# A change to a kernel

A Trainium2 kernel in raw Bass. Each change is traced through the code before it is run; then its result is given, and at the end why.

## The inputs

From the reference program:

~~~python
kernel_name = 'mk_conv_preact_d1_conv_nchw128_r4_7ad01b'
~~~

The reference program's inputs, by name, type and shape:

~~~text
x: float32 [32, 32, 110, 110]
L0_conv_conv_w: float32 [1, 32, 7, 7]
L0_conv_conv_b: float32 [1]
L0_conv_bn_g: float32 [1]
L0_conv_bn_b: float32 [1]
L0_conv_bn_m: float32 [1]
L0_conv_bn_v: float32 [1]
L0_conv_w_qkv: float32 [96, 32]
L0_conv_b_qkv: float32 [96]
L0_conv_w_o: float32 [32, 32]
L0_conv_b_o: float32 [32]
L0_conv_ln1_g: float32 [32]
L0_conv_ln1_b: float32 [32]
L0_conv_w1: float32 [64, 32]
L0_conv_b1: float32 [64]
L0_conv_w2: float32 [32, 64]
L0_conv_b2: float32 [32]
L0_conv_ln2_g: float32 [32]
L0_conv_ln2_b: float32 [32]
~~~

## The kernel

This version passes the check below. Parts that the changes do not touch are left out, as marked.

~~~python
import concourse.bass as bass
from concourse import mybir
from contextlib import ExitStack
def preact_conv_token_attention(
    nc, x, conv_w, conv_b, bn_g, bn_b, bn_m, bn_v, w_qkvT, b_qkv, w_oT, b_o, ln1_g, ln1_b,
    w1T, b1, w2T, b2, ln2_g, ln2_b, pos, const, out,
):
    f32, bf16, fp16, u32 = mybir.dt.float32, mybir.dt.bfloat16, mybir.dt.float16, mybir.dt.uint32
    ALU, ACT, AX = mybir.AluOpType, mybir.ActivationFunctionType, mybir.AxisListType.X
    B, C, H, _ = x.shape
    HW = H * H
    NB = 128 // C
    G = B // NB
    NH, HD = 8, C // 8
    K, HALF = 192, 96
    KS, DIL = 7, 5
    U = 30
# ... lines 18 to 26 left out
    TOPK_STEPS = 25
# ... lines 28 to 33 left out
    with ctx:
        def sb(name, shape, dt=f32):
            return ctx.enter_context(nc.sbuf_tensor(name, shape, dt))
# ... lines 37 to 39 left out
        def raised(name, per=1, step=1):
            s = ctx.enter_context(nc.semaphore(name))
            counted[s.name] = per, step
            return s
        def upto(s, g, k=None):
            per, step = counted[s.name]
            return step * (per * g + (per if k is None else k + 1))
        NCONST = const.shape[1]
        cst = sb("cst", [128, NCONST])
        at = [0]
# ... lines 50 to 58 left out
        iota_k = take(H, K)
        slot_col = take(HALF, 2)
# ... lines 61 to 66 left out
        bones = sb("bones", [128, 128], bf16)
        zrow = sb("zrow", [H, H])
        w_conv = sb("w_conv", [128, 8, 128])
        w_small = sb("w_small", [128, KS, KS])
        wq = sb("wq", [128, 128])
        wk = sb("wk", [128, 128])
        wv = sb("wv", [128, 128])
        wo = sb("wo", [128, 128])
        w1 = sb("w1", [128, 2, 128])
        w2 = sb("w2", [128, 64])
        qk_bias = sb("qk_bias", [128, 2])
# ... lines 78 to 84 stand in the diff
        imp_b = sb("imp_b", [128, 2 * IW], bf16)
        wgt = sb("wgt", [128, 2, 4 * H])
        res = sb("res", [128, RING * H])
        stats = sb("stats", [128, 28, 6])
        mom = sb("mom", [128, G * NB, 6])
        cvr = sb("cvr", [KS * OUT_T, 2, CW])
        y7 = sb("y7", [H, NB, KS, H])
        yy = sb("yy", [H, NB, H])
# ... lines 93 to 99 stand in the diff
        tb = sb("tb", [H, NB])
        gt = sb("gt", [H, NB, H], bf16)
        eq_cg = sb("eq_cg", [H, 2, NB, H], bf16)
        eq, cg = eq_cg[:, 0], eq_cg[:, 1]
        ce = sb("ce", [H, NB, H])
        tot = sb("tot", [H, 8])
        off = sb("off", [H, 16])
        startend = sb("startend", [H, 2 * NB])
        cs = sb("cs", [H, NB, 112], bf16)
        hot_a = eq_cg[:].rearrange("p a b j -> p (a b j)")[:, 0:NB * K].rearrange("p (b k) -> p b k", k=K)
        hot = sb("hot", [H, NB, K], bf16)
        im = ce
        parts = sb("parts", [H, 3, NB, H], bf16)
        col = sb("col", [HALF, 8])
# ... lines 114 to 119 left out
        tok_t = sb("tok_t", [128, K])
        q_t = sb("q_t", [128, K])
        k_b = sb("k_b", [128, NB, K])
        vpad = sb("vpad", [HALF, 2, NB * NH + 3, 8])
        qm = sb("qm", [128, NH, K])
        pr = sb("pr", [128, 2, 6, K])
        least = sb("least", [128, 2, 2])
        pt = sb("pt", [HALF, 2, 2, 6 * 128])
        o_t = sb("o_t", [128, K])
        rden = sb("rden", [HALF, 2, 4])
        o_tok = sb("o_tok", [HALF, 2, NB, C])
        act_t = sb("act_t", [128, K])
        hid = sb("hid", [128, 2, K])
# ... lines 133 to 139 left out
        tr = pb("tr", [128, 512])
# ... lines 141 to 144 left out
        COUNT, OFFS, TOTS, THR = 440, 468, 476, 484
# ... lines 146 to 158 left out
        rstd_ok = raised("rstd_ok", NB)
        xn_ok = raised("xn_ok", 3 * NB)
        conv_ok = raised("conv_ok", 16)
        cv_cp = raised("cv_cp", 16)
        cv_w = [raised(f"cv_w{i}", NB, 16) for i in range(2)]
        y7_in = [raised(f"y7_in{b}", 1, 32) for b in range(NB)]
        y_ok = raised("y_ok", NB)
        gelu_ok = raised("gelu_ok")
        imp_ok = raised("imp_ok", 2)
        imp_w = raised("imp_w", 1, 16)
        flat_in = raised("flat_in", 1, 16)
# ... lines 170 to 175 stand in the diff
        tot_ok = raised("tot_ok")
        off_ok = raised("off_ok")
        hot_ok = raised("hot_ok")
        pick_ok = raised("pick_ok")
        pick_rd = raised("pick_rd")
        im_ok = raised("im_ok")
        part_ok = raised("part_ok")
        parts_w = raised("parts_w", 1, 16)
        idx_ok = raised("idx_ok")
        tok_in = raised("tok_in", 1, 24 * 16)
        diag_ok = raised("diag_ok")
# ... lines 187 to 209 left out
        t1_cp = raised("t1_cp")
        h_ok = raised("h_ok")
        h_cp = raised("h_cp")
        ff_ok = raised("ff_ok")
        v2_ok = raised("v2_ok")
        t2_ok = raised("t2_ok")
        scat = raised("scat", 1, 8 * 16)
        rt_in = [raised(f"rt_in{i}", 1, 16) for i in range(RT)]
        ib_in = [raised(f"ib_in{i}", 2, 48) for i in range(2)]
        pad_w = raised("pad_w", 1, 64)
        rt_tr = raised("rt_tr", U)
        ib_ok = raised("ib_ok", U)
        wgt_ok = raised("wgt_ok", U)
        res_ok = raised("res_ok", U)
        fin_ok = raised("fin_ok", U)
        out_w = [raised(f"out_w{i}", 1, 64) for i in range(4)]
        own = {e: ctx.enter_context(nc.semaphore(f"own_{e}")) for e in ("dve", "act", "pool")}
        block = ctx.enter_context(nc.Block())
        LOAD, INTO, MOMENTS, NORMAL = -21, -11, -5, (-3, -2, -1)
        TAPS, SUM, GELU, IMP_OUT, FLAT = (10, 17, 25, 31), (15, 23, 28, 33), 34, 36, 38
        SEARCH, IMP_IN = 40, 58
        MASKS, SCANS, RANKS, HOT, PICK, INDEX = 65, 66, 68, 70, 72, 72
        GATHER, GATHERS = 74, (3, 3, 3, 3, 3, 3, 3, 3)
        REST, SPLIT, PARTS_OUT = 75, (83, 84, 85), 88
        EMBED, PROJECT, SCORES = 82, 86, 87
        MIX, NORM, FEED, NORM2 = SCORES + 27, SCORES + 28, SCORES + 31, SCORES + 34
        SCATTER, BACK = SCORES + 36, SCORES + 42
        IMPB = (BACK - 3, BACK + 1, BACK + 9, BACK + 16)
        SLOTS = range(INTO, U * G + BACK + 2)
        TWO_BANKS = next(g for g in range(G + 1) if U * g + BACK > U * (G - 1) + INTO + U - 1)
        def back_bank(g, u):
            return xb if g >= TWO_BANKS and u % 2 else tr
        def at(slot, first, n=1):
            g, k = (slot - first) // U, (slot - first) % U
            return [(g, k)] if k < n and 0 <= g < G else []
# ... lines 245 to 248 left out
        for v, at0 in enumerate((0, 5, 10, 17)):
            for d, ks in enumerate(((0,), (1,), (2,), (3,), (4, 5))):
# ... lines 251 to 253 left out
                value_at[at0 + 5 + d] = (2 * v + d // 2, d % 2)
        rounds = [[] for _ in range(U)]
        round_end = {}
        for b in range(NB):
            for r in range(4):
                slot = BASE[b] + 2 * r
                if 2 * r + 1 < TALL[b]:
                    rounds[slot].append((4 * b + r, 0, 2))
                    rounds[slot + 1].append((4 * b + r, 2, 4))
                    round_end[slot + 1] = 4 * b + r
                else:
                    rounds[slot].append((4 * b + r, 0, 2))
                    rounds[slot].append((4 * b + r, 2, 4))
                    round_end[slot] = 4 * b + r
        def spans(u):
            parts = []
            for r in range(4 * u, 4 * u + 4):
                if parts and parts[-1][0] == r // RQ:
                    parts[-1][2] += H
                else:
                    parts.append([r // RQ, H * (r - 4 * u), H])
            return parts
        loads = [0]
        x_rows = x.rearrange("m c (q r) j -> m c q (r j)", r=5)
        out_rows = out.rearrange("m c (q r) j -> m c q (r j)", r=5)
        def bands(image, s, first, last):
            return image[:, 4 * first + s:min(4 * last, H // 5):4, :]
        def load_x(eng, m, s):
# ... lines 282 to 287 left out
        def _(sp):
# ... lines 289 to 298 left out
            for b in range(NB):
                q = slice(C * b, C * b + C)
                for n, w in enumerate((wq, wk, wv)):
# ... lines 302 to 309 left out
            for n, v in enumerate((b_qkv[2 * C:3 * C], b_o, ln1_g, ln1_b, b2, ln2_g, ln2_b)):
                load(rep[:, n], v.rearrange("(o p c) -> o p c", o=1, p=1).broadcast_to([HALF, NB, C]))
            for n, v in enumerate((conv_b, bn_g, bn_b, bn_m, bn_v)):
# ... lines 313 to 329 left out
                sp.dma_start(rt[:, n % RT, :], table_jn[g][:, 512 * u:512 * u + 512]).then_inc(rt_in[n % RT], 16)
            def imp_parts_in(g, b):
                if b == 0:
                    sp.wait_ge(pad_w, upto(pad_w, 0))
                    sp.wait_ge(parts_w, upto(parts_w, g))
                if b >= 2:
                    sp.wait_ge(ib_ok, upto(ib_ok, g, (RQ * (b - 1) - 1) // 4))
                elif g:
                    sp.wait_ge(ib_ok, upto(ib_ok, g - 1, (RQ * (b + 3) - 1) // 4))
                for q in range(3):
                    sp.dma_start(imp_b[4 * q:4 * q + 4, IW * (b % 2):IW * (b % 2) + IW].rearrange("s (k r) -> s k r", r=BW),
                                 parts_dram[g, q, b].rearrange("(k s r) j -> s k (r j)", s=4, r=5)).then_inc(ib_in[b % 2], 16)
            def out_store(g, o):
                n = 12 * g + o
                sp.wait_ge(fin_ok, upto(fin_ok, g, (10 * o + 9) // 4))
                for s in range(4):
                    dst = bands(out_rows[NB * g + o // 3], s, 2 * (o % 3), 2 * (o % 3) + 2)
                    sp.dma_start(dst, res[C * s:C * s + C, 10 * H * (n % 4):10 * H * (n % 4) + dst.shape[1] * BW
                                          ].rearrange("p (q r) -> p q r", r=BW)).then_inc(out_w[n % 4], 16)
            def round_out(g, r):
                b, q = r // 4, r // 2 % 2
                sp.wait_ge(cv_cp, upto(cv_cp, g, r))
                if g:
                    sp.wait_ge(y7_in[b], upto(y7_in[b], g - 1))
                sp.dma_start(conv_rows[2 * b + q, 0:KS * OUT_T * CW].rearrange("(p x) -> p x", x=CW), cvr[:, q, :]
                             ).then_inc(cv_w[q], 16)
            def taps_in(g, b):
                for q in range(2):
                    sp.wait_ge(cv_w[q], upto(cv_w[q], g, b))
# ... lines 359 to 386 left out
            for s in SLOTS:
# ... lines 388 to 393 left out
                for g, n in at(s, BACK - 2, 2):
                    for u in range(4 * n, min(4 * n + 4, RT)):
                        back_in(g, u)
                for g, n in at(s, BACK + 1, U - RT):
# ... lines 398 to 406 left out
                for g, n in at(s, BACK + 2, U):
# ... lines 408 to 422 left out
        def _(pe):
            mm = nc.tensor.matmul
            def unit_in(g, u):
# ... lines 426 to 432 left out
                elif g:
# ... lines 434 to 436 left out
                bank = tr if g == 0 and u % 2 else xb
# ... lines 438 to 441 left out
            def conv_part(g, r, first, last_z):
                b, q, half = r // 4, r // 2 % 2, r % 2
                m = NB * g + b
                if first == 0:
                    if r:
                        pe.wait_ge(cv_cp, upto(cv_cp, g, r - 1))
                    elif g:
# ... lines 449 to 459 left out
            def count(g, k):
                for value in backed[-1:]:
                    pe.wait_ge(res_ok, value)
                pe.wait_ge(cnt_ok, upto(cnt_ok, g, k))
                mm(tr[:, COUNT + k:COUNT + k + 1], blk[:], cnt[:], start=True, stop=True).then_inc(cnt_sum, 1)
                searched.append(upto(small_rd, g, k))
            def unit_back(g, u):
                n = U * g + u
                bank = back_bank(g, u)
                if bank is tr:
                    for value in backed[-1:]:
                        pe.wait_ge(res_ok, value)
                    for value in searched[-1:]:
                        pe.wait_ge(small_rd, value)
                    backed.append(upto(res_ok, g, u))
                else:
                    pe.wait_ge(xt_cp, upto(xt_cp, G - 1))
                    for value in backed_xb[-1:]:
                        pe.wait_ge(res_ok, value)
                    backed_xb.append(upto(res_ok, g, u))
                pe.wait_ge(rt_in[n % RT], upto(rt_in[n % RT], n // RT))
                for r in range(4):
                    last = nc.tensor.transpose(bank[:, H * r:H * r + H], rt[0:H, n % RT, 128 * r:128 * r + 128], ident[0:H, 0:H])
                last.then_inc(rt_tr, 1)
            def spread(g, u):
# ... lines 485 to 489 left out
                elif g:
# ... lines 491 to 493 left out
            def thresholds(g):
                for value in backed[-1:]:
                    pe.wait_ge(res_ok, value)
                searched.append(upto(small_rd, g, TOPK_STEPS))
                pe.wait_ge(tsel_ok, upto(tsel_ok, g))
                mm(tr[0:H, THR:THR + NB], ones[:, 0:H], tsel[:], start=True, stop=True).then_inc(tb_ok, 1)
            def offsets(g):
                for value in backed[-1:]:
                    pe.wait_ge(res_ok, value)
                searched.append(upto(small_rd, g))
                pe.wait_ge(tot_ok, upto(tot_ok, g))
                mm(tr[0:H, OFFS:OFFS + 8], tri, tot[:], start=True, stop=True)
                mm(tr[0:H, TOTS:TOTS + 8], ones[0:H, 0:H], tot[:], start=True, stop=True).then_inc(off_ok, 1)
# ... lines 507 to 530 left out
            def project(g):
# ... lines 532 to 539 left out
                mm(sc[:, 0, 0:K], wq[:], tok_t[:], start=True, stop=True)
                mm(sc[:, 1, 0:K], wk[:], tok_t[:], start=True, stop=True)
# ... lines 542 to 545 left out
            def scores(g, k):
# ... lines 547 to 549 left out
                if b == 0:
                    pe.wait_ge(qm_ok, upto(qm_ok, g, (256 * m + 255) // (2 * K)))
# ... lines 552 to 555 left out
                for t in range(2):
                    last = mm(sc[:, k % 2, K * t:K * t + K], queries[:, 256 * m + 128 * t:256 * m + 128 * t + 128],
# ... lines 558 to 570 left out
            def values(g, unit):
# ... lines 572 to 578 left out
                for kh in range(2):
                    for q in range(4):
                        h = NH * b + 4 * hh + q
                        last = mm(ms[32 * q:32 * q + 32, 0:K], vpad[:, kh, h:h + 4, :].rearrange("p h d -> p (h d)"),
                                  pt[:, unit % 2, kh, K * q:K * q + K], start=kh == 0, stop=kh == 1, skip_group_check=True)
# ... lines 584 to 613 left out
            def feed_in(g):
# ... lines 615 to 618 left out
                for pair in range(2):
                    last = mm(sc[:, 1, K * pair:K * pair + K], w1[:, pair, :], act_t[:], start=True, stop=True)
# ... lines 621 to 630 left out
            for s in SLOTS:
# ... lines 632 to 640 left out
                for g, n in at(s, BACK, U):
                    unit_back(g, n)
# ... lines 643 to 648 left out
                for g, n in at(s, BACK - 1, U):
# ... lines 650 to 674 left out
                for g, n in at(s, SEARCH, TOPK_STEPS):
                    count(g, n)
# ... lines 677 to 687 left out
        def _(act):
            mine = [0]
            A = nc.scalar.activation
            def link(ins):
                mine[0] += 1
                ins.then_inc(own["act"], 1)
                act.wait_ge(own["act"], mine[0])
            def unit_in(g, u):
# ... lines 696 to 701 left out
                bank = tr if g == 0 and u % 2 else xb
                nc.scalar.copy(xt[0:H, n % 4, :], bank[0:H, :]).then_inc(xt_cp, 1)
            def quadrants(g, b):
                act.wait_ge(stat_ok, upto(stat_ok, g, b))
                nc.scalar.copy(stats[0:C, 8:16, :], stats[C:2 * C, 0:8, :])
                nc.scalar.copy(stats[0:C, 16:22, :], stats[2 * C:3 * C, 0:6, :])
                nc.scalar.copy(stats[0:C, 22:28, :], stats[3 * C:4 * C, 0:6, :]).then_inc(stat_cp, 1)
            def round_copy(g, r):
                b, q, half = r // 4, r // 2 % 2, r % 2
                act.wait_ge(conv_ok, upto(conv_ok, g, r))
                if half == 0 and (g or b):
# ... lines 713 to 718 stand in the diff
                       scale=bn[:, 5:6], bias=bn[:, 6:7]))
                A(ge[:], ge[:], ACT.Exp, scale=-1.0).then_inc(gelu_ok, 1)
            def unit_back(g, u):
                n = U * g + u
                act.wait_ge(ib_ok, upto(ib_ok, g, u))
                if n >= 2:
                    act.wait_ge(res_ok, upto(res_ok, 0, n - 2))
                for b, at0, w in spans(u):
                    last = A(wgt[:, n % 2, at0:at0 + w], ib[:, at0:at0 + w], ACT.Identity, scale=mom[:, NB * g + b, 2:3],
                             bias=eps_col[:, 1:2])
                last.then_inc(wgt_ok, 1)
            def embed(g):
                act.wait_ge(tokt_ok, upto(tokt_ok, g))
                nc.scalar.copy(tok_t[:], pp[:, 0:K]).then_inc(tokt_cp, 1)
            def project(g):
# ... lines 734 to 737 left out
                A(q_t[:], sc[:, 0, 0:K], ACT.Identity, scale=-HD ** -0.5, bias=qk_bias[:, 0:1]).then_inc(qk_cp, 1)
                for b in range(NB):
                    rows = slice(C * b, C * b + C)
                    last = A(k_b[rows, b, :], sc[rows, 1, 0:K], ACT.Identity, bias=qk_bias[rows, 1:2])
                last.then_inc(qk_cp, 1)
            def exps(g, k):
# ... lines 744 to 747 left out
                elif m == 0 and g:
                    act.wait_ge(pt_tr, upto(pt_tr, g - 1))
                for t in range(2):
                    last = A(pr[:, unit % 2, 2 * m + t, :], sc[:, k % 2, K * t:K * t + K], ACT.Exp,
                             scale=-1.0, bias=least[:, k % 2, t:t + 1])
                last.then_inc(e_ok, 1)
            def turn(g, k):
# ... lines 755 to 758 left out
                elif m == 0 and g:
# ... lines 760 to 762 left out
            def values(g, unit):
# ... lines 764 to 766 left out
                elif g:
                    act.wait_ge(ot_tr, upto(ot_tr, g - 1))
                nc.scalar.copy(o_t[:], ms[:, 0:K]).then_inc(ot_cp, 1)
            def mix(g):
                act.wait_ge(oa_tr, upto(oa_tr, g))
                nc.scalar.copy(act_t[:], ms[:, 256:256 + K]).then_inc(oa_cp, 1)
            def feed(g):
                act.wait_ge(t1_tr, upto(t1_tr, g))
                nc.scalar.copy(act_t[:], ms[:, 256:256 + K]).then_inc(t1_cp, 1)
            def feed_in(g):
                act.wait_ge(h_ok, upto(h_ok, g))
                A(hid[:].rearrange("p a q -> p (a q)"), sc[:, 1, 0:2 * K], ACT.Relu, bias=b1_col[:]).then_inc(h_cp, 1)
            def finish(g, u):
                act.wait_ge(res_ok, upto(res_ok, g, u))
                first = 4 * H * ((U * g + u) % (RING // 4))
                for b, at0, w in spans(u):
                    v = res[:, first + at0:first + at0 + w]
                    last = A(v, v, ACT.Identity, bias=mom[:, NB * g + b, 0:1])
                last.then_inc(fin_ok, 1)
            for m in range(1, XI):
                for s in range(4):
                    load_x(act, m, s)
            quadrants(0, 0)
            for s in SLOTS:
                if s == 24:
                    act.wait_ge(ready, 16 * NL)
                    link(nc.scalar.mul(qk_bias[:, 0:1], qk_bias[:, 0:1], -HD ** -0.5))
                for g, n in at(s, SCORES + 1, U):
                    for k in score_at.get(n, []):
                        exps(g, k)
                for g, n in at(s, INTO, U):
                    unit_in(g, n)
                for g, b, n in images(s, MOMENTS):
                    if g or b:
                        quadrants(g, b)
                for g, n in at(s, SCORES, U):
                    for k in turn_at.get(n, [])[0:1]:
                        turn(g, k)
# ... lines 805 to 811 stand in the diff
                        turn(g, k)
                for g, n in at(s, SCORES, U):
                    if n in value_at and value_at[n][1] == 0:
                        values(g, value_at[n][0])
                for g, n in at(s, 0, U):
                    if n in round_end:
                        round_copy(g, round_end[n])
                for g, n in at(s, MIX):
                    mix(g)
                for g, n in at(s, FEED):
                    feed(g)
                for g, n in at(s, FEED + 1):
                    feed_in(g)
                for g, n in at(s, EMBED + 3):
                    embed(g)
                for g, n in at(s, PROJECT):
# ... lines 828 to 833 stand in the diff
            mine = [0]
            def link(ins):
                mine[0] += 1
                ins.then_inc(own["pool"], 1)
                pool.wait_ge(own["pool"], mine[0])
            def normalise(g, b, part):
                m = NB * g + b
                if part == 0:
                    pool.wait_ge(var_ok, upto(var_ok, g, b))
                    link(gp.tensor_tensor(mom[0:C, m, 2:3], mom[0:C, m, 4:5], eps_col[0:C, 0:1], ALU.pow))
                    for q in range(1, NB):
# ... lines 845 to 850 left out
                gp.tensor_scalar(v, v, mom[:, m, 3:4], mom[:, m, 2:3], ALU.add, ALU.mult).then_inc(xn_ok, 1)
            def split(g, n):
# ... lines 853 to 856 left out
                if n < 2:
                    link(gp.tensor_copy(parts[:, n], im[:]))
                    link(gp.tensor_tensor(im[:], im[:], parts[:, n], ALU.subtract))
# ... lines 860 to 875 left out
            def masked(g, pair):
                if pair == 0:
                    pool.wait_ge(qk_cp, upto(qk_cp, g, 0))
                    if g:
                        pool.wait_ge(s_ok, upto(s_ok, g - 1))
                for h in range(2 * pair, 2 * pair + 2):
                    last = gp.tensor_scalar(qm[:, h, :], q_t[:], head_mask[:, h:h + 1], 1.0, ALU.mult, ALU.mult)
                last.then_inc(qm_ok, 1)
            def finish(g, u):
                pool.wait_ge(res_ok, upto(res_ok, g, u))
                first = 4 * H * ((U * g + u) % (RING // 4))
                for b, at0, w in spans(u):
                    v = res[:, first + at0:first + at0 + w]
                    last = gp.tensor_scalar(v, v, 1.0, mom[:, NB * g + b, 0:1], ALU.mult, ALU.add)
                last.then_inc(fin_ok, 1)
            def norm_last(gain, shift, out_v):
                lo, hi = out_v[:, 0:NB], out_v[:, NB:2 * NB]
                link(gp.tensor_tensor(rs[:, 2, :], rs[:, 1, :], power_in, ALU.pow))
                link(gp.tensor_tensor(out_v[:], out_v[:], rs[:, 2, :].unsqueeze(2).to_broadcast([HALF, 8, C]), ALU.mult))
                gp.tensor_tensor(lo, lo, rep[:, gain], ALU.mult)
                link(gp.tensor_tensor(hi, hi, rep[:, gain], ALU.mult))
                gp.tensor_tensor(lo, lo, rep[:, shift], ALU.add)
                return gp.tensor_tensor(hi, hi, rep[:, shift], ALU.add)
            def scatter(g, part):
                pool.wait_ge(t2_ok, upto(t2_ok, g))
                for k in range(2 * part, 2 * part + 2):
                    gp.indirect_dma_start(table[g], bass.IndirectOffsetOnAxis(ap=idx[:, g % 2, 0, k:k + 1], axis=0),
                                          rb[:, k, :], None).then_inc(scat, 16)
            power_in = eps_col[0:HALF, 0:1].broadcast_to([HALF, 8])
            for s in SLOTS:
# ... lines 906 to 911 stand in the diff
                for g, n in at(s, NORM + 1):
                    pool.wait_ge(v1_ok, upto(v1_ok, g))
                    norm_last(2, 3, ra).then_inc(t1_ok, 1)
                for g, n in at(s, NORM2 + 1):
                    pool.wait_ge(v2_ok, upto(v2_ok, g))
                    link(norm_last(5, 6, rb))
                    gp.tensor_tensor(rb[:], rb[:], tok_x[:, g % 2], ALU.add).then_inc(t2_ok, 1)
                for g, n in at(s, GATHER, len(GATHERS)):
                    for k in range(sum(GATHERS[:n]), sum(GATHERS[:n + 1])):
                        gather(g, k)
                for g, n in at(s, SCATTER, 4):
# ... lines 923 to 930 left out
        def _(dve):
            v = nc.vector
            mine = [0]
            def post(ins):
                mine[0] += 1
                ins.then_inc(own["dve"], 1)
            def sync():
                dve.wait_ge(own["dve"], mine[0])
            def link(ins):
                post(ins)
                sync()
            CHUNKS = (0, 460, 918, 1376, 1834, 2292, 2750, 3026, 3300)
            def piece(m, n):
# ... lines 944 to 947 left out
                ins = v.bn_stats(stats[0:p, n, :], X[0:p, m % XI, lo:hi])
                if n == 7:
                    ins.then_inc(stat_ok, 1)
                else:
                    post(ins)
            def moments(m):
                dve.wait_ge(stat_cp, upto(stat_cp, m // NB, m % NB))
                link(v.bn_aggr(mom[0:C, m, 0:2], stats[0:C].rearrange("p a b -> p (a b)")))
                post(v.tensor_scalar(mom[0:C, m, 3:4], mom[0:C, m, 0:1], -1.0, None, ALU.mult))
                v.tensor_scalar(mom[0:C, m, 4:5], mom[0:C, m, 1:2], EPS, None, ALU.add).then_inc(var_ok, 1)
            def count(g, k):
# ... lines 959 to 973 stand in the diff
                    link(v.tensor_tensor(th[:, 3:4], th[:, 1:2], th[:, 2:3], ALU.add))
            def find_first(g):
                v.tensor_scalar(tsel[:], first_chunk, th[:, 3:4], None, ALU.mult).then_inc(tsel_ok, 1)
            def find_masks(g):
                dve.wait_ge(tb_ok, upto(tb_ok, g))
                v.tensor_copy(tb[:], tr[0:H, THR:THR + NB]).then_inc(small_rd, 1)
                dve.wait_ge(small_rd, upto(small_rd, g, TOPK_STEPS))
                dve.wait_ge(imp_in, upto(imp_in, g))
                if g:
                    dve.wait_ge(part_ok, upto(part_ok, g - 1))
                level = tb[:].unsqueeze(2).to_broadcast([H, NB, H])
                post(v.tensor_tensor(gt[:], imp[:], level, ALU.is_gt))
                post(v.tensor_tensor(eq, imp[:], level, ALU.is_equal))
            def find_greater(g):
                sync()
                for b in range(NB):
                    post(v.tensor_tensor_scan(cg[:, b], gt[:, b], zrow[:], 0.0, ALU.add, ALU.add))
            def find_equal(g):
                sync()
                for b in range(NB):
                    post(v.tensor_tensor_scan(ce[:, b], eq[:, b], zrow[:], 0.0, ALU.add, ALU.add))
                sync()
                link(v.tensor_copy(tot[:, 0:NB], cg[:, :, H - 1]))
                v.tensor_copy(tot[:, NB:2 * NB], ce[:, :, H - 1]).then_inc(tot_ok, 1)
            def find_ranks(g):
                dve.wait_ge(off_ok, upto(off_ok, g))
                post(v.tensor_copy(off[:, 0:8], tr[0:H, OFFS:OFFS + 8]))
                v.tensor_scalar(off[:, 8:12], tr[0:H, TOTS:TOTS + 4], -1.0, float(K), ALU.mult, ALU.add).then_inc(small_rd, 1)
                dve.wait_ge(small_rd, upto(small_rd, g))
                for b in range(NB):
                    post(v.tensor_scalar(ce[:, b], ce[:, b], off[:, 4 + b:5 + b], off[:, 8 + b:9 + b], ALU.add, ALU.min))
                post(v.tensor_tensor(off[:, 12:16], off[:, 4:8], off[:, 8:12], ALU.min))
            def find_places(g):
                sync()
                for b in range(NB):
                    post(v.scalar_tensor_tensor(cs[:, b, 0:H], cg[:, b], off[:, b:b + 1], ce[:, b], op0=ALU.add, op1=ALU.add))
                post(v.tensor_tensor(startend[:, 0:NB], off[:, 0:4], off[:, 12:16], ALU.add))
                sync()
                post(v.tensor_copy(startend[:, NB:2 * NB], cs[:, :, H - 1]))
            def find_hot(g, half):
# ... lines 1014 to 1017 left out
                for b in two:
                    post(v.tensor_scalar(hot_a[:, b], iota_k, startend[:, b:b + 1], None, ALU.is_ge))
                sync()
                for b in two:
                    ins = v.scalar_tensor_tensor(hot[:, b], iota_k, startend[:, NB + b:NB + b + 1], hot_a[:, b],
                                                 op0=ALU.is_lt, op1=ALU.mult)
                    if b < NB - 1:
                        post(ins)
                    else:
                        ins.then_inc(hot_ok, 1)
            def find_rest(g):
                post(v.tensor_tensor(gt[:, :, 1:H], cs[:, :, 1:H], cs[:, :, 0:H - 1], ALU.subtract))
                post(v.tensor_tensor(gt[:, :, 0], cs[:, :, 0], startend[:, 0:NB], ALU.subtract))
                sync()
                v.scalar_tensor_tensor(im[:].rearrange("p b j -> p (b j)"), gt[:].rearrange("p b j -> p (b j)"), 0.5,
                                       imp[:].rearrange("p b j -> p (b j)"), op0=ALU.is_lt, op1=ALU.mult).then_inc(im_ok, 1)
            def find_index(g, half):
                dve.wait_ge(pick_ok, upto(pick_ok, g))
                ranks = sc[0:HALF, half, 0:448].rearrange("p (b j) -> p b j", j=112)
                below = junk[0:HALF].rearrange("p (b j) -> p b j", j=H)
                sync()
                link(v.tensor_scalar(below, ranks[:, :, 0:H], slot_col[:, half:half + 1], None, ALU.is_le))
                post(v.reduce_sum(col[:, NB * half:NB * half + NB], below, AX))
                sync()
                if half == 0:
                    return
                for half in range(2):
                    ks = slice(NB * half, NB * half + NB)
                    ranks = sc[0:HALF, half, 0:448].rearrange("p (b j) -> p b j", j=112)
                    post(v.scalar_tensor_tensor(pixf[:, 2, ks], ranks[:, :, 110], float(H), col[:, ks], op0=ALU.mult, op1=ALU.add))
                    last = v.scalar_tensor_tensor(pixf[:, 0, ks], col[:, ks], 480.0, ranks[:, :, 111], op0=ALU.mult, op1=ALU.add)
                    if half == 0:
                        post(last)
                last.then_inc(pick_rd, 1)
                dve.wait_ge(pick_rd, upto(pick_rd, g))
                sync()
                post(v.tensor_tensor(pixf[:, 0], pixf[:, 0], tab_base, ALU.add))
                post(v.tensor_tensor(pixf[:, 1], pixf[:, 2], imp_base, ALU.add))
# ... lines 1056 to 1059 left out
            def importance_sum(g, b):
                dve.wait_ge(y7_in[b], upto(y7_in[b], g))
                v.reduce_sum(yy[:, b], y7[:, b].rearrange("p k j -> p j k"), AX).then_inc(y_ok, 1)
            def importance(g, n):
# ... lines 1064 to 1066 left out
                link(v.tensor_scalar(yy[:, b], ge[:, b], 1.0, None, ALU.add))
                v.reciprocal(ge[:, b], yy[:, b]).then_inc(imp_ok, 1)
            def diagonals(g):
                eye = ident[0:C, 0:C].unsqueeze(1).to_broadcast([C, NB, C])
                for half, kind in enumerate((0, 2)):
                    last = v.tensor_tensor(diag[:, 128 * half:128 * half + 128].rearrange("p (b c) -> p b c", c=C), eye,
                                           mom[0:C, NB * g:NB * g + NB, kind].unsqueeze(2).to_broadcast([C, NB, C]), ALU.mult)
                    if half == 0:
                        post(last)
                last.then_inc(diag_ok, 1)
            def embed(g):
# ... lines 1078 to 1082 left out
                for half in range(2):
                    ks = slice(NB * half, NB * half + NB)
                    post(v.tensor_tensor(tok[:, ks], tok_x[:, g % 2, ks], m, ALU.subtract))
                sync()
                for half in range(2):
                    ks = slice(NB * half, NB * half + NB)
                    post(v.tensor_tensor(tok[:, ks], tok[:, ks], r, ALU.mult))
                sync()
                link(v.tensor_tensor(tok[:], tok[:], tok_imp[:].unsqueeze(2).to_broadcast([HALF, 8, C]), ALU.mult))
                v.tensor_tensor(tok[:], tok[:], tok_pos[:], ALU.add).then_inc(tok_ok, 1)
            def value_rows(g):
                dve.wait_ge(qkv_ok, upto(qkv_ok, g))
                for half in range(2):
                    last = v.tensor_tensor(vpad[:, half, 0:NB * NH, 0:HD],
                                           ms[0:HALF, 128 * half:128 * half + 128].rearrange("p (h d) -> p h d", d=HD),
                                           rep[:, 0].rearrange("p b (h d) -> p (b h) d", d=HD), ALU.add)
                    if half == 0:
                        post(last)
                last.then_inc(v_cp, 1)
            def least_of(g, k):
# ... lines 1103 to 1105 left out
                elif g:
                    dve.wait_ge(e_ok, upto(e_ok, g - 1))
                v.tensor_reduce(least[:, k % 2], sc[:, k % 2, 0:2 * K].rearrange("p (h q) -> p h q", q=K),
                                AX, ALU.min).then_inc(least_ok, 1)
            def values(g, unit):
# ... lines 1111 to 1113 left out
                link(v.reciprocal(rden[:], o[:, :, :, HD]))
# ... lines 1115 to 1117 left out
            def norm_first(y, bias, res_in, out_v):
                for half in range(2):
                    post(v.tensor_tensor(out_v[:, halves[half]], y[:, halves[half]], rep[:, bias], ALU.add))
                sync()
                link(v.tensor_tensor(out_v[:], out_v[:], res_in[:], ALU.add))
                link(v.reduce_sum(rs[:, 0, :], out_v[:], AX))
                link(v.tensor_scalar(rs[:, 0, :], rs[:, 0, :], 1.0 / C, None, ALU.mult))
                link(v.tensor_tensor(out_v[:], out_v[:], rs[:, 0, :].unsqueeze(2).to_broadcast([HALF, 8, C]), ALU.subtract))
                link(v.tensor_tensor(sq[:], out_v[:], out_v[:], ALU.mult))
                link(v.reduce_sum(rs[:, 3, :], sq[:], AX))
                return v.tensor_scalar(rs[:, 1, :], rs[:, 3, :], 1.0 / C, EPS, ALU.mult, ALU.add)
            def unit_back(g, u):
                n = U * g + u
                dve.wait_ge(rt_tr, upto(rt_tr, g, u))
                dve.wait_ge(wgt_ok, upto(wgt_ok, g, u))
                if 4 * n >= RING:
                    for o in range((4 * n - RING) // 10, (4 * n + 3 - RING) // 10 + 1):
                        dve.wait_ge(out_w[o % 4], upto(out_w[o % 4], o // 4))
                first = 4 * H * (n % (RING // 4))
                for b, at0, w in spans(u):
                    last = v.scalar_tensor_tensor(res[:, first + at0:first + at0 + w], back_bank(g, u)[:, at0:at0 + w],
                                                  mom[:, NB * g + b, 0:1], wgt[:, n % 2, at0:at0 + w],
                                                  op0=ALU.subtract, op1=ALU.mult)
                    if at0 + w < 4 * H:
                        post(last)
                last.then_inc(res_ok, 1)
            for w in (ms, imp_b, w_conv, wq, wk, wv, wo, w1, w2, y7, vpad, zrow, xt, mom, cvr, rs, k_b):
# ... lines 1145 to 1150 stand in the diff
            for n in range(8):
                piece(0, n)
            moments(0)
            dve.wait_ge(cst_in, upto(cst_in, 0))
            dve.wait_ge(w_in, upto(w_in, 0))
            for z in range(8):
                for s in range(4):
                    low = 4 * (z // 4 * 2 + z % 4) + s - OUT_T * (z // 4) - 3
                    t0, t1 = max(0, low), min(OUT_T - 1, low + KS - 1)
                    if t0 <= t1 and 4 * (z // 4 * 2 + z % 4) + s < 2 * OUT_T:
                        q = slice(C * s, C * s + C)
                        taps = w_conv[q, z, 0:KS * OUT_T].rearrange("p (k t) -> p k t", t=OUT_T)
                        post(v.tensor_copy(taps[:, :, t0:t1 + 1], w_small[q, :, t0 - low:t1 - low + 1]))
            post(v.tensor_copy(blk[:], blk_f))
            for b in range(NB):
                post(v.tensor_copy(cs[:, b, 110:112], row_cols))
            sync()
            v.tensor_copy(bones[:], bones_f).then_inc(dve_set, 1)
            for s in SLOTS:
                if s == 26:
                    dve.wait_ge(ready, 16 * NL)
                    link(v.tensor_scalar(bn[:, 7:8], bn[:, 4:5], EPS, None, ALU.add))
                    v.tensor_tensor(bn[:, 6:7], bn[:, 0:1], bn[:, 3:4], ALU.subtract).then_inc(dve_set, 1)
                if s == 29:
                    dve.wait_ge(bn_rstd, upto(bn_rstd, 0))
# ... lines 1176 to 1185 stand in the diff
                    if n in value_at and value_at[n][1]:
                        values(g, value_at[n][0])
                for g, n in at(s, SCORES, U):
                    for k in score_at.get(n, [])[0:1]:
                        least_of(g, k)
                for g, n in at(s, PROJECT + 1):
                    value_rows(g)
                for g, b, n in images(s, INTO, 6):
                    if g or b:
                        for k in ((0, 1), (2,), (3,), (4,), (5,), (6, 7))[n]:
                            piece(NB * g + b, k)
# ... lines 1197 to 1204 stand in the diff
                    find_ranks(g)
                for b in range(NB):
                    for g, n in at(s, SUM[b]):
                        importance_sum(g, b)
                for g, n in at(s, GELU + 1):
                    importance(g, 0)
                for g, n in at(s, MASKS - 1):
                    find_first(g)
                for g, n in at(s, SCANS):
                    find_greater(g)
                for g, n in at(s, SCANS + 1):
# ... lines 1216 to 1241 left out
def constants(H, C, NB, NH, K):
# ... lines 1243 to 1249 left out
    return np.concatenate([wide(a) for a in (
        np.eye(128), np.ones((128, 128)), rows[:, None] < rows[None, :], p[:, None] // 32 == p[None, :] // 32,
        (p[:, None] % C // (C // NH)) == np.arange(NH)[None, :], np.tile(np.arange(K), (H, 1)),
# ... lines 1253 to 1271 left out
    B, C, H, _ = a["x"].shape
# ... lines 1273 to 1288 left out
~~~

## The check

Each version is built for the chip and then run in the instruction-level simulator with its race detector on. The run must end, and the outputs must be finite and agree with the reference within bounds. A version can fail by a data race, a semaphore race, a deadlock, NaN or inf, wrong values, a read of memory that it has not written, or a refusal by the build. The simulator fills memory that was never written with NaN and refuses most reads of bytes that still belong to an earlier tile.

## Change 1, to the kernel above

~~~diff
--- before.py
+++ after.py
@@ -78,7 +78,7 @@
         b1_col = sb("b1_col", [128, 1])
         rep = sb("rep", [HALF, 7, NB, C])
         bn = sb("bn", [H, 8])
-        eps_col = sb("eps_col", [128, 2])
+        eps_col = sb("eps_col", [128, 3])
         X = sb("X", [128, XI, IW])
         xt = sb("xt", [112, 4, 512])
         rt = sb("rt", [112, RT, 512])
@@ -93,7 +93,7 @@
         ge = sb("ge", [H, NB, H])
         imp = sb("imp", [H, NB, H])
         flat = sb("flat", [128, FL])
-        th = sb("th", [128, 4])
+        th = sb("th", [128, 5])
         cnt = sb("cnt", [128, 1], fp16)
         tsel = sb("tsel", [128, NB])
         junk = sb("junk", [128, 4 * H], bf16)
@@ -170,6 +170,7 @@
         imp_in = raised("imp_in", 1, 16)
         cnt_ok = raised("cnt_ok", TOPK_STEPS)
         cnt_sum = raised("cnt_sum", TOPK_STEPS)
+        th_ok = raised("th_ok", TOPK_STEPS - 2)
         small_rd = raised("small_rd", TOPK_STEPS + 2)
         tsel_ok = raised("tsel_ok")
         tb_ok = raised("tb_ok")
@@ -713,6 +714,11 @@
                     act.wait_ge(cv_w[q], upto(cv_w[q], 0, NB * g + b - 1))
                 rows = cvr[:, q, :].rearrange("p (r j) -> p r j", j=H + 15)[:, 3 * half:5 if half else 3, 15:H + 15]
                 nc.scalar.copy(rows, cv[0:KS * OUT_T, 0:CUT[half]].rearrange("p (r j) -> p r j", j=H)).then_inc(cv_cp, 1)
+            def refine(g, k):
+                act.wait_ge(cnt_sum, upto(cnt_sum, g, k))
+                A(th[:, 4:5], tr[:, COUNT + k:COUNT + k + 1], ACT.Sign, bias=eps_col[:, 2:3]).then_inc(small_rd, 1)
+                act.wait_ge(small_rd, upto(small_rd, g, k))
+                A(th[:, 0:1], th[:, 4:5], ACT.Identity, scale=2.0 ** -(k + 2), bias=th[:, 0:1]).then_inc(th_ok, 1)
             def importance(g):
                 act.wait_ge(y_ok, upto(y_ok, g))
                 link(A(ge[:].rearrange("p b j -> p (b j)"), yy[:].rearrange("p b j -> p (b j)"), ACT.Gelu,
@@ -805,7 +811,7 @@
                 for g, n in at(s, BACK - 1, U):
                     unit_back(g, n)
                 for g, n in at(s, BACK + 1, U):
-                    if True:
+                    if (s - GATHER) % U < len(GATHERS) or (s - SCATTER) % U < 4:
                         finish(g, n)
                 for g, n in at(s, SCORES, U):
                     for k in turn_at.get(n, [])[1:2]:
@@ -828,6 +834,8 @@
                     project(g)
                 for g, n in at(s, GELU):
                     importance(g)
+                for g, n in at(s, SEARCH, TOPK_STEPS - 2):
+                    refine(g, n)
         @block.gpsimd
         def _(pool):
             gp = nc.gpsimd
@@ -906,6 +914,9 @@
                 if s == 27:
                     pool.wait_ge(dve_set, upto(dve_set, 0, 2))
                     gp.tensor_tensor(bn[:, 7:8], bn[:, 7:8], eps_col[0:H, 0:1], ALU.pow).then_inc(bn_rstd, 1)
+                for g, n in at(s, BACK + 1, U):
+                    if not ((s - GATHER) % U < len(GATHERS) or (s - SCATTER) % U < 4):
+                        finish(g, n)
                 for k, first in enumerate((PROJECT, PROJECT, PROJECT + 1, PROJECT + 2)):
                     for g, n in at(s, first):
                         masked(g, k)
@@ -959,15 +970,15 @@
                 if k == 0:
                     dve.wait_ge(flat_in, upto(flat_in, g))
                     link(v.memset(th[:, 0:1], 0.4375 + 0.5))
+                elif k < TOPK_STEPS - 1:
+                    dve.wait_ge(th_ok, upto(th_ok, g, k - 1))
                 v.tensor_scalar(junk[:, 0:FL], flat[:], th[:, 0:1], None, ALU.is_ge, ALU.add, accum_out=cnt[:]).then_inc(cnt_ok, 1)
             def refine(g, k):
                 dve.wait_ge(cnt_sum, upto(cnt_sum, g, k))
                 step = 2.0 ** -(k + 1)
                 v.tensor_scalar(th[:, 1:2], tr[:, COUNT + k:COUNT + k + 1], K - 0.5, step, ALU.is_ge, ALU.mult).then_inc(small_rd, 1)
                 dve.wait_ge(small_rd, upto(small_rd, g, k))
-                if k < TOPK_STEPS - 2:
-                    link(v.tensor_scalar(th[:, 0:1], th[:, 1:2], -step / 2, th[:, 0:1], ALU.add, ALU.add))
-                elif k == TOPK_STEPS - 2:
+                if k == TOPK_STEPS - 2:
                     link(v.scalar_tensor_tensor(th[:, 2:3], th[:, 1:2], -step, th[:, 0:1], op0=ALU.add, op1=ALU.add))
                     link(v.tensor_scalar(th[:, 0:1], th[:, 2:3], step / 2, None, ALU.add))
                 else:
@@ -1145,6 +1156,7 @@
                 post(v.memset(w[:], 0.0))
             post(v.memset(eps_col[:, 0:1], -0.5))
             post(v.memset(eps_col[:, 1:2], 1.0))
+            post(v.memset(eps_col[:, 2:3], 0.5 - K))
             sync()
             v.memset(X[64:128, :, 5 * BW:IW], 0.0).then_inc(x_pad, 1)
             v.memset(vpad[:, :, 0:NB * NH, HD:HD + 1], 1.0).then_inc(dve_set, 1)
@@ -1176,10 +1188,10 @@
                     dve.wait_ge(dve_set, upto(dve_set, 0, 2))
                     link(v.tensor_tensor(bn[:, 5:6], bn[:, 1:2], bn[:, 7:8], ALU.mult))
                     link(v.tensor_scalar(bn[:, 6:7], bn[:, 6:7], bn[:, 5:6], bn[:, 2:3], ALU.mult, ALU.add))
+                for g, n in at(s, BACK, U):
+                    unit_back(g, n)
                 for g, n in at(s, SEARCH, TOPK_STEPS):
                     count(g, n)
-                for g, n in at(s, BACK, U):
-                    unit_back(g, n)
                 for g, n in at(s, GELU + 2):
                     importance(g, 1)
                 for g, n in at(s, SCORES + 1, U):
@@ -1197,8 +1209,8 @@
                 for g, n in at(s, SCORES, U):
                     for k in score_at.get(n, [])[1:2]:
                         least_of(g, k)
-                for g, n in at(s, SEARCH, TOPK_STEPS):
-                    refine(g, n)
+                for g, n in at(s, SEARCH + TOPK_STEPS - 2, 2):
+                    refine(g, TOPK_STEPS - 2 + n)
                 for g, n in at(s, MASKS):
                     find_masks(g)
                 for g, n in at(s, RANKS):
~~~

### Trace

1. Hunks in order.
 - `eps_col` grows to 3 columns and `th` to 5: 8 more bytes per partition.
 - New semaphore `th_ok`, 23 counts per group.
 - New ACT `refine`: reads `tr[:, COUNT+k]`, writes `th[:, 4:5]` and `th[:, 0:1]`, raises `small_rd` and `th_ok`.
 - ACT `finish` is now conditional on the slot.
 - ACT calls `refine` last in a slot, for 23 steps.
 - Pool calls `finish` in the complementary slots.
 - DVE `count` waits on `th_ok` for k = 1..23. DVE `refine` loses the k < 23 branch.
 - A memset fills `eps_col[:, 2:3]` with 0.5 - K.
 - DVE runs `unit_back` before `count`.
 - DVE `refine` runs only from slot SEARCH + 23, for 2 slots.

2. Arithmetic of the new step. The old update was {step or 0} - step/2 with step = 2^-(k+1), so ±2^-(k+2). The new one is Sign(count - 191.5) times 2^-(k+2), plus `th[:, 0:1]`. Counts are whole numbers, so Sign never sees zero. The values agree, and the [128,1] bias operands are legal for ACTIVATE.

3. Does `th[:, 0:1]` stay ordered?
 - k = 0: DVE's `link(v.memset(...))` completes, then the count raises `cnt_ok`. PE raises `cnt_sum`, on which ACT waits before writing.
 - k = 12: DVE waits `upto(th_ok, g, 11)` = 23g+12.
 - k = 23: the wait is 23g+23, the last increment, and DVE `refine` 23 then reads the same word.
 - k = 24: no wait is needed, because `refine` 23 wrote the word through `link`.
 - The memset of the next group follows the `th_ok` 23g+23 wait.
 `th[:, 4:5]` is read after `act.wait_ge(small_rd, upto(small_rd, g, k))`. Its rewrite at k+1 follows `cnt_sum` k+1, which depends on `th_ok` k. All these accesses are ordered.

4. `small_rd` now has two raising engines. ACT gives 27g+1..27g+23; DVE gives 27g+24 and 27g+25 (`refine` 23 and 24), 27g+26 (`find_masks`) and 27g+27 (`find_ranks`). DVE's 24th increment follows the `cnt_sum` of count 23, which followed `th_ok` 22, raised after ACT's 23rd. ACT's first increment of group g+1 follows `cnt_sum`, which follows DVE's count, issued after DVE waited on `find_ranks`' own increment. The chain is total, so each value names one increment.

5. Does ACT's read of `tr` meet DVE or PE in that bank? PE `unit_back` on `tr` waits `searched[-1]`, so ACT's read of step k finishes before the next transposes and DVE's read of them. PE `count` waits `backed[-1]` on `res_ok`, so DVE's read of `tr` ends before the column that ACT reads. Count k+1 sits behind `th_ok` k. Units on `xb` use another bank. No conflict appears.

6. Does moving DVE `unit_back` ahead of `count` close a cycle? In slot s it needs `rt_tr` from PE, whose `unit_back` stands before PE's `count`, and `wgt_ok` from ACT's `unit_back` of slot s-1 (BACK - 1). PE `unit_back` needs `small_rd` from ACT's `refine` at the end of slot s-1. Only after that does PE `count` need `res_ok` and `cnt_ok`. The printed edges give no cycle. Some helpers are left out and are not judged.

7. `eps_col[:, 2:3]` is set by `post`, followed by `sync()` and later `dve_set` and `cnt_ok` increments. ACT reads it after `cnt_sum`, downstream of DVE's first count, so it is initialised. `refine` 23 and 24 run at slots 63 and 64, before `find_first` at 64 in the loop. Those trips are right.

8. Now `finish`. SCORES = 87 gives SCATTER = 123 and BACK = 129. ACT takes s mod 30 in 14..21 (GATHER = 74) and in 3..6 (SCATTER); Pool takes the rest. Unit u of a group finishes at slot 130 + 30g + u:
 - u 0..3, residues 10..13: Pool;
 - u 4..11, residues 14..21: ACT;
 - u 12..22, residues 22..2: Pool;
 - u 23..26: ACT;
 - u 27..29: Pool.
 Every unit is processed exactly once. Pool's operands are `res` and `mom` in SBUF, which it may access.

9. Both versions end in `last.then_inc(fin_ok, 1)`, and SP reads the count as if units finished in order: `sp.wait_ge(fin_ok, upto(fin_ok, g, (10 * o + 9) // 4))`. What orders Pool's unit 3 before ACT's units 4 and 5? Each `finish` waits only `res_ok` for its own unit, raised by DVE. In group 0, store o = 1 waits for (19)//4 = 4, value 5. The intended increments are Pool 0..3 and ACT 4. Pool 0, 1, 2 with ACT 4 and ACT 5 also make 5. ACT 5 needs `res_ok` 6 and nothing from Pool 3. The engines have separate instruction streams that meet only through semaphores, as the Trainium skill's architecture overview states.

10. Could ring reuse order them? DVE `unit_back` waits `out_w` once 4n >= RING. RING's value is left out. The slot `10 * H * (n % 4)` in `out_store` needs space for 40 rows. At 40 the first such wait is at unit 10 and covers store 0 only. That gives no edge from Pool 3 to ACT 5.

11. Could other traffic order them? In the last group, slots 133 to 135 relative to g come after its conv, search, gather and scores, and no later group exists. DVE's `res_ok` never depends on Pool's `finish`, and ACT's `unit_back` waits `ib_ok` and `res_ok` only. The printed lines hold no Pool-to-ACT wait. The reverse switch has the same gap: Pool 12 needs nothing from ACT 11. Store o = 4 waits for unit 12, value 223 in the last group, which Pool 12 and Pool 13 can bring about there while ACT 11 is outstanding.

12. Consequence: SP's wait can be met by different increments, and the store could then read `res` rows still being updated. The output race follows from the ambiguous count. Before the change ACT alone raised `fin_ok`, and its strict FIFO kept the meaning of the count.

13. Weighing. The search rewrite closes through `th_ok`, `cnt_sum` and `small_rd`. The split of `finish` leaves one counter raised by two unordered engines and waited on at partial counts. The forecast is a semaphore race on `fin_ok`, with a data race on `res` as its companion. What remains uncertain is whether a left-out line orders the two engines.

Verdict before the run: it fails with a semaphore race (chance of passing: 22 in 100).

### Result

The version failed with a semaphore race.

~~~text
SemaphoreRace: Activation (I-11824) increments semaphore 196:fin_ok from 4 to 5 and is not ordered after SP (I-777)'s wait for it >= 3, which can be met by Pool (I-15265) (incremented it to 1), Pool (I-15267) (incremented it to 2), Pool (I-15269) (incremented it to 3) and also by Pool (I-15265) (incremented it to 1), Pool (I-15267) (incremented it to 2) and this update: on hardware the wait may pass after either.
~~~

## Trying a fix

Step 9 found it: two unordered engines raise `fin_ok`. The message shows group 0's first store: SP's wait for 3 counts three Pool increments, while Activation's increment to 5 can replace the third. Each `finish` must follow its predecessor, which keeps SP's counts and both shares.

~~~diff
--- before.py
+++ after.py
@@ -785,4 +785,6 @@
             def finish(g, u):
                 act.wait_ge(res_ok, upto(res_ok, g, u))
+                if g or u:
+                    act.wait_ge(fin_ok, U * g + u)
                 first = 4 * H * ((U * g + u) % (RING // 4))
                 for b, at0, w in spans(u):
@@ -892,4 +894,6 @@
             def finish(g, u):
                 pool.wait_ge(res_ok, upto(res_ok, g, u))
+                if g or u:
+                    pool.wait_ge(fin_ok, U * g + u)
                 first = 4 * H * ((U * g + u) % (RING // 4))
                 for b, at0, w in spans(u):
~~~

Unit n now waits for `fin_ok` n, so its increment to n + 1 follows all earlier ones on either engine, and each SP count names one set of finished units. The new risk is a cycle between Activation and Pool. Every added edge points to the preceding slot, and the printed lines close no loop. A left-out wait, or a fault in the search that this race hid, remains the smaller risk. Chance of passing: 85 in 100.

The patched version failed with a data race.

~~~text
RaceCondition: Single-core race (core 0)
WRITE(junk) without proper synchronization with prior op WRITE(junk) which is DVE instruction #1534, but this WRITE is only synchronized with DVE instructions through #1532.
Prior Instruction I-19927 : DVE TensorScalarPtr wait:S[th_ok]>=163 out=[dt.bfloat16@junk_set:[[440, 128], [1, 379]], dt.float16@cnt_set:[[1, 128], [1, 1]]] in=[dt.float32@flat_set:[[379, 128], [1, 379]], dt.float32@th_set:[[5, 128], [1, 1]]] op0=AluOpType.is_ge reverse0=False op1=AluOpType.add reverse1=False apply_transpose=False is_tensor_scalar_addr=False is_scalar_tensor_tensor=False is_tensor_tensor_scan=False negate_second_output=False  update:S[cnt_ok]++1
[cut]
~~~

### A second try, on top of the first

The first fault is gone; the `fin_ok` patch held, and a fault it hid now shows. The prior write of `junk` is a count: `th_ok` 163 is 23 * 7 + 2, so group 7, k = 2, slot 252. The later writer's line is cut. It is likely `find_index` of group 6, since INDEX + 180 is 252, and its `below` is `junk`. Its `sync()` covers only work up to the last posted instruction, while the count raises `cnt_ok`. Until the change, DVE's `refine` stood between them, waiting `cnt_sum` and linking; the hunk that starts it at SEARCH + 23 removed that. Earlier groups likely escaped through posted `piece` calls. DVE must again know its count complete before later work in the slot. A wait on `cnt_ok` in the old place supplies this for every step, without the removed round trip.

~~~diff
--- before.py
+++ after.py
@@ -1214,4 +1214,6 @@
                     for k in score_at.get(n, [])[1:2]:
                         least_of(g, k)
+                for g, n in at(s, SEARCH, TOPK_STEPS - 2):
+                    dve.wait_ge(cnt_ok, upto(cnt_ok, g, n))
                 for g, n in at(s, SEARCH + TOPK_STEPS - 2, 2):
                     refine(g, TOPK_STEPS - 2 + n)
~~~

The wait names 25g + n + 1, which the count issued earlier in the same slot raises, so it cannot deadlock and only DVE raises the counter. It orders `junk` before `find_index`. The removed link also covered DVE work between the count and `refine`, such as `least_of` and `values`; this wait does not. A left-out helper that leaned on that link could still race, which is the main risk. Chance of passing: 76 in 100.

The patched version passed the check.

The runs confirm that the chained waits end the `fin_ok` race and that a wait on `cnt_ok` ends the race on `junk`; no chip ran the patched version. It cures both but adds more order than needed: each `finish` waits for the one before it to complete, also where the same engine runs both, and the `cnt_ok` wait stands in 23 steps of every group, though one reuse of `junk` was reported. "for every step" is false: the wait serves steps 0 to 22, and `refine` serves the last two. `find_index` as the later writer, and the `piece` calls as what saved earlier groups, were guesses that rest on left-out lines.

## Why change 1 failed

The rule comes from the message: an increment that a wait does not count, but that can help meet it in place of one it counts, must be ordered after the wait, or after the increments that the wait counts; Activation's is ordered after neither. In the first kernel `if True:` left Activation as the sole producer, in order. A chip could be harmed: the store could send `res` rows whose mean has not been added back.

The second failure adds a rule: a wait or a link also orders its own engine's earlier compute work, where that work comes before the compute increments it counts, ahead of what the engine issues next, so removing it can uncover reuse of scratch memory far from the lines changed.

The trace in hindsight. The forecast was right about the first fault. Step 9 decided it, with the two `then_inc` lines and the partial-count wait. Its example, o = 1 with value 5, is sound, but the reported wait is the earlier o = 0.

Step 11 is false where it says "DVE's `res_ok` never depends on Pool's `finish`". DVE's `unit_back` waits `out_w` once `4 * n >= RING`, and the store that raises `out_w` follows the `fin_ok` wait. Step 10 had shown this path, assuming a RING of 40; it does not reach units 0 to 4 of group 0.

Step 13 went too far in saying that the search rewrite closes. Step 3 followed `th` alone, and no step asked what else DVE's removed wait and link had ordered; `junk`, which `find_index` shares with the count, was never traced. The companion race on `res`, of steps 12 and 13, was not reported.

To carry over. When work that raised one counted semaphore is split between two engines, check every wait on it for a sum that the faster engine's later increments can reach; order those increments after the wait or after the ones that it counts, or give each engine its own counter. When a wait or link is removed, list all earlier work of that engine that it also ordered, scratch tiles included.
